# A change to a kernel

A Trainium2 kernel in raw Bass for eight cores. Each change is traced through the code before it is run; then its result is given, and at the end why.

## The inputs

From the reference program:

~~~python
kernel_name = 'mk_adaln_d2_jaxref_r8_2eeb36'
~~~

The reference program's inputs, by name, type and shape, before any split over the cores:

~~~text
L0_attn_x: float32 [16, 512, 128]
L0_attn_Wq: float32 [128, 512]
L0_attn_Wk: float32 [128, 512]
L0_attn_Wv: float32 [128, 512]
L0_attn_Wout: float32 [512, 128]
L0_attn_bout: float32 [128]
L0_ffn_w_gate: float32 [128, 8]
L0_ffn_w_expert: float32 [128, 128]
L0_ffn_b_expert: float32 [128]
L0_c: float32 [16, 128]
L0_wmod: float32 [128, 768]
L1_attn_Wq: float32 [128, 128]
L1_attn_Wk: float32 [128, 128]
L1_attn_Wv: float32 [128, 128]
L1_attn_bias_table: float32 [255, 16]
L1_attn_ln_gamma: float32 [128]
L1_attn_ln_beta: float32 [128]
L1_ffn_w_router: float32 [128, 8]
L1_ffn_w_gating: float32 [128, 8]
L1_ffn_w_gate: float32 [8, 128, 512]
L1_ffn_w_up: float32 [8, 128, 512]
L1_ffn_w_down: float32 [8, 512, 128]
L1_c: float32 [16, 128]
L1_wmod: float32 [128, 768]
~~~

## The kernel

This version passes the check below. Parts that the changes do not touch are left out, as marked.

~~~python
import numpy as np
import concourse.bass as bass
from concourse import mybir
from concourse.alu_op_type import AluOpType as ALU
from contextlib import ExitStack
F32 = mybir.dt.float32
F32R = mybir.dt.float32r
I32 = mybir.dt.int32
ACT = mybir.ActivationFunctionType
X = mybir.AxisListType.X
CORES = 8
BATCHES, S, D = 16, 512, 128
# ... lines 13 to 16 left out
P = 128
NC = S // P
EPS = 1e-5
H0, DH0 = 8, 64
PAIRS = H0 // 2
# ... lines 22 to 25 left out
G, HG = 4, 4
# ... lines 27 to 36 left out
def path_steps(total):
# ... lines 38 to 69 left out
    for s in (("load",), ("init", 0), ("ln", 0), ("lnb", 0), ("init", 1), ("ht", 0), ("scb",),
              ("proj0", 0), ("v0", 0), ("v0", 1), ("gates",), ("xp",)):
        add(0, *s)
    for i in range(4):
        add(0, "max0", 0, i)
    add(0, "proj0", 1)
    add(0, "init", 2)
    add(0, "mt0", 0)
    for k in range(total):
        for p in range(PAIRS):
            maxima, turned = ahead(k, p)
            prev = (k, p - 1) if p else (k - 1, PAIRS - 1)
            for jc in range(NC):
# ... lines 83 to 92 left out
                if k == 0 and (p, jc) in ((1, 0), (2, 0)):
                    add(0, "init", 2 + p)
                if jc == 1 and prev[0] >= 0:
                    add(prev[0], "z0", prev[1])
                if jc == 1 and 0 < PAIRS * k + p <= E1:
                    add(k, "expert", PAIRS * k + p - 1)
# ... lines 99 to 117 left out
        for jc in range(NC):
# ... lines 119 to 166 left out
def mixture_steps(k):
    steps = []
    for n in range(NF + 2):
        if n < NF:
            steps.append((k, ("gu", n)))
        if n >= 2:
            steps.append((k, ("down", n - 2)))
    return steps
UNITS = {"gates", "ht", "v0", "proj0", "max0", "mt0", "sc0", "z0", "out0", "gate0", "pos", "v1", "tv",
         "proj1", "max1", "mt1", "sc1", "d1", "nat", "route", "gu", "count", "full"}
SIDE = {"gates", "mt0", "z0", "out0", "count", "full", "pos"}
# ... lines 178 to 181 left out
        self.path, self.k, self.col = path, k, path.cols[k]
# ... lines 183 to 189 left out
        self.slot, self.before, last, n = {}, {}, [None] * (NU + 1), 0
# ... lines 191 to 203 left out
    def __init__(self, sem, per, early, base=0):
        self.sem, self.per, self.early, self.base = sem, per, early, base
    def at(self, path, batch, n=0):
        assert -self.per <= n < self.per
        if n < 0:
            batch, n = batch - 1, n + self.per
        if batch < 0:
            return self.base
        has = self.early if path.prefix(batch) else self.per
        before = sum(self.early if path.prefix(k) else self.per for k in range(batch))
        return self.base + before + min(n + 1, has)
class Chain:
    def __init__(self, sem):
        self.sem, self.n = sem, 0
# ... lines 218 to 220 left out
def build_program(nc, x, cT, wmod, wqkv0, wout0, bout0, wg0, we0, be0, wqk1, wv1T, table, t_last,
                  gamma, beta, wr1, wgu1, wd1, counted, out):
    ctx = ExitStack()
    with ctx:
        def sb(name, shape, dt=F32):
            return ctx.enter_context(nc.sbuf_tensor(name, shape, dt))
        def sem(name):
            return ctx.enter_context(nc.semaphore(name))
        def signal(name, per, early, base=0):
            return Signal(sem(name), per, early, base)
# ... lines 231 to 243 left out
        wgate = sb("wgate", [P, 2, 2, D])
        ident = sb("ident", [P, P])
# ... lines 246 to 252 stand in the diff
        gam = sb("gam", [P, D])
        bet = sb("bet", [P, D])
# ... lines 255 to 263 left out
        shift = sb("shift", [P, NC])
        nrm = sb("nrm", [P, NC, D])
# ... lines 266 to 279 stand in the diff
        sm3 = sb("sm3", [P, NC, E1])
# ... lines 281 to 287 stand in the diff
        hs = sb("hs", [P, NH, S])
        th = sb("th", [P, 2, S])
# ... lines 290 to 297 stand in the diff
        rz0 = th[:, 0, :]
        rzb = th[:, 1, :]
# ... lines 300 to 316 left out
        ring = [ctx.enter_context(nc.psum_tensor(f"ring{u}", [P, 2, S], F32)) for u in range(NU)]
        O = ctx.enter_context(nc.psum_tensor("O", [P, S], F32))
        side = ctx.enter_context(nc.psum_tensor("Y", [P, 1, S], F32))
# ... lines 320 to 329 left out
        s_rows = sem("selector_rows_written")
        s_ffn = sem("loaded_ffn")
# ... lines 332 to 339 stand in the diff
        s_modc = sem("mod_columns")
# ... lines 341 to 366 left out
        down_ps = signal("down_ps", NF, 0)
# ... lines 368 to 374 stand in the diff
        oc0_up = signal("oc0_up", PAIRS, PAIRS)
# ... lines 376 to 378 left out
        hi1_up = signal("hi1_up", 2 * G, 0)
# ... lines 380 to 385 left out
        gates_up = signal("gates_up", 1, 1)
# ... lines 387 to 393 stand in the diff
        o0_up = signal("o0_up", PAIRS, PAIRS)
# ... lines 395 to 420 left out
        km_up = signal("km_up", HG * G, 0)
        g1_up = signal("g1_up", 1, 0)
        xb_up = signal("xb_up", 1, 0)
# ... lines 424 to 430 stand in the diff
            if k == "gates":
                return gates_up, 0
            if k == "ht":
                return (h32_up[s[1]]), 0
# ... lines 435 to 441 stand in the diff
                return m0_up, s[1]
# ... lines 443 to 475 left out
        def run(eng, parts, chains=()):
            def walk(path, steps):
                for k, step in steps:
                    if step[0] in parts:
                        parts[step[0]](path.batches[k], *step[1:])
            walk(SHORT, SHORT.steps[:JOINED])
            counts = [c.n for c in chains]
            eng.wait_ge(flag_up.sem, flag_up.at(SHORT, EARLY - 1))
            with eng.If(eng.value_load(flag[0:1, 0:1], min_val=0, max_val=1) > 0):
                walk(LONG, LONG.steps[JOINED:])
            with eng.Else():
                for c, n in zip(chains, counts):
                    c.n = n
                walk(SHORT, SHORT.steps[JOINED:])
        def unit(ph, *s):
            return ring[ph.path.slot[ph.k, s]]
# ... lines 492 to 499 left out
        w0_parts = [slice(H0 * DH0 * q, H0 * DH0 * (q + 1)) for q in range(3)]
        def as32(ap):
            return ap.bitcast(F32)
# ... lines 503 to 506 left out
        def _(sp):
            xv = x.rearrange("b (c p) d -> b p c d", p=P)
            ov = out.rearrange("b (c p) d -> b p c d", p=P)
            sp.dma_start(craw, cT).then_inc(s_c, 16)
            sp.dma_start(xin[:, :, :], xv[0]).then_inc(x_in.sem, 16)
            for l in range(2):
                sp.dma_start(rawm.rearrange("p (l k) d -> p l k d", l=2)[:, :, 2 * l:2 * l + 2, :],
                             wmod[:, :, 3 * l:3 * l + 2, :]).then_inc(s_mod, 16)
            sp.dma_start(raw0, wqkv0).then_inc(s_wq, 16)
            for k in range(2):
                sp.dma_start(wgate[:, :, k, :], wmod[:, :, 2 + 3 * k, :]).then_inc(s_wgate, 16)
            sp.dma_start(bo[:, :], bout0.partition_broadcast(P)).then_inc(s_bo, 16)
            def init(ph, n):
                if n == 2:
                    sp.dma_start(raw1, wqk1).then_inc(s_w1, 16)
                    sp.wait_ge(s_tab, 1)
                    sp.dma_start(rawt[:, P:P + TAB], table).then_inc(s_tabx, 16)
                    for dst, src in ((wo[:, :, :], wout0.rearrange("(a p) d -> p a d", p=P)),
# ... lines 525 to 529 left out
                        sp.dma_start(dst, src).then_inc(s_small, 16)
                if n == 4:
                    sp.wait_ge(s_tab, 2)
                    sp.dma_start(tabx, rawt).then_inc(stored.sem, 16)
                    sp.wait_ge(stored.sem, 16)
                    sp.dma_start(biasd[:, :, :], bass.AP(tensor=tabx.tensor, offset=0,
                                                         ap=[[1, P], [384, H1], [1, 2 * P]])).then_inc(s_tabx, 16)
            def expert(ph, e):
                sp.dma_start(wgu[:, e, :, :], wgu1[:, e, :, :]).then_inc(s_ffn, 16)
                sp.dma_start(wd[:, e, :, :], wd1[:, e, :, :]).then_inc(s_ffn, 16)
            def load(ph):
                if ph.k == 0:
                    return
# ... lines 543 to 558 stand in the diff
                        rows = slice(2 * i, 2 * i + 2)
                        sp.wait_ge(fout_up.sem, fout_up.at(ph.path, ph.k, i))
# ... lines 561 to 567 stand in the diff
            pool.memset(upper[:, :], 1.0).then_inc(s_gconst, 1)
            pool.memset(mask[:, :], 1.0).then_inc(s_gconst, 1)
            pool.wait_ge(s_gconst, 3)
            pool.affine_select(out=ident[:, :], in_=ident[:, :], compare_op=ALU.not_equal, fill=1.0,
                               base=0, pattern=[[-1, P]], channel_multiplier=1).then_inc(s_gconst, 1)
            pool.affine_select(out=upper[:, :], in_=upper[:, :], compare_op=ALU.is_ge, fill=0.0,
                               base=0, pattern=[[1, P]], channel_multiplier=-1).then_inc(s_gconst, 1)
            for qd in range(3):
                for lo in (True, False):
                    mk = mask[QR * qd:QR * qd + QR, :]
                    pool.affine_select(out=mk, in_=mk, compare_op=ALU.is_ge, fill=0.0,
                                       base=0 if lo else DH1 - 1, pattern=[[-DH1 if lo else DH1, HG]],
                                       channel_multiplier=1 if lo else -1).then_inc(s_gconst, 1)
                    pool.wait_ge(s_gconst, 6 + 2 * qd + (not lo))
            pool.memset(neghalf[:, :], -0.5).then_inc(s_gconst, 1)
# ... lines 583 to 588 stand in the diff
                if ph.k == 0:
                    pool.wait_ge(s_silu, 2)
                pool.tensor_copy(scb, sT[:, :, ph.col:ph.col + 1].broadcast_to([P, 2, P])).then_inc(scb_up.sem, 1)
            def xp(ph):
# ... lines 593 to 599 left out
                pool.tensor_tensor(xres[:, ph.par, :, :], xin[:, :, :], gbo.unsqueeze(1).broadcast_to([P, NC, D]),
# ... lines 601 to 620 left out
            def v1(ph):
# ... lines 622 to 629 left out
                pool.tensor_tensor(vt.rearrange("p c (h m) -> p c h m", h=H1), V1[:, :, :, 0:DH1],
                                   tlast[:, :].unsqueeze(1).unsqueeze(3).broadcast_to([P, NC, H1, DH1]),
                                   ALU.mult).then_inc(vt_up.sem, 1)
            def tv_step(ph):
# ... lines 634 to 638 left out
                pool.tensor_tensor(xres[:, ph.par, :, :], xres[:, ph.par, :, :],
                                   gbeta.unsqueeze(1).broadcast_to([P, NC, D]), ALU.add
                                   ).then_inc(xb_up.sem, 1)
# ... lines 642 to 649 stand in the diff
            def gu(ph, n):
# ... lines 651 to 657 stand in the diff
                [pool_a])
        @block.scalar
        def _(act):
            ID, EXP, TANH, COPY = ACT.Identity, ACT.Exp, ACT.Tanh, ACT.Copy
            act.wait_ge(s_c, 16)
# ... lines 663 to 680 stand in the diff
                if t == l == 0:
                    act.wait_ge(s_modc, 2)
# ... lines 683 to 693 left out
            def v0(ph, i):
                act.wait_ge(v0_ps.sem, v0_ps.at(ph.path, ph.k, i))
                act.wait_ge(pv0_ps.sem, pv0_ps.at(ph.path, ph.k, -1))
# ... lines 697 to 712 stand in the diff
                if p or t:
                    k, q = (t, p - 1) if p else (t - 1, PAIRS - 1)
                    act.wait_ge(pv0_ps.sem, pv0_ps.at(ph.path, k, NC * q + jc))
                    act.wait_ge(ps0_up.sem, ps0_up.at(ph.path, k, 3 * q + max(jc - 1, 0)))
                act.activation(Pt[:, jc, :, :], unit(ph, "sc0", p, jc)[:, :, :], EXP,
                               scale=SCALE0).then_inc(p0_up.sem, 1)
            def pv0(ph, p, jc):
# ... lines 720 to 725 left out
                act.activation(pairs_out[q % len(pairs_out)], O[:, :], COPY).then_inc(oc0_up.sem, 1)
            def z0(ph, p):
                act.wait_ge(z0_ps.sem, z0_ps.at(ph.path, ph.k, p))
                act.wait_ge(o0_up.sem, o0_up.at(ph.path, ph.k, p - 1))
                act.activation(rz0, unit(ph, "z0", p)[:, 0, :], COPY).then_inc(zc_up.sem, 1)
            def zt_step(ph, p):
                act.wait_ge(rz_up.sem, rz_up.at(ph.path, ph.k, p))
                act.activation(rzb.rearrange("p (b c) -> p b c", c=QR),
                               rzs[:, :].unsqueeze(2).broadcast_to([P, S // QR, QR]), COPY).then_inc(rzb_up.sem, 1)
# ... lines 735 to 737 left out
            def v1(ph):
# ... lines 739 to 745 left out
                u = unit(ph, "v1")
                act.activation(V1[:, :, :, 0:DH1], u[:, 0, :].rearrange("p (c h m) -> p c h m", c=NC, h=H1),
                               COPY).then_inc(v1_up.sem, 1)
            def tv_step(ph):
                act.wait_ge(tv_ps.sem, tv_ps.at(ph.path, ph.k))
                act.activation(tv[1 - ph.first], unit(ph, "tv")[:, 0, 0:D], COPY).then_inc(tv_up.sem, 1)
            def proj1(ph, g):
                t = ph.k
                act.wait_ge(proj1_ps.sem, proj1_ps.at(ph.path, t, g))
# ... lines 755 to 761 stand in the diff
            def sc1(ph, g, jc, hp):
                t, n = ph.k, 2 * (NC * g + jc) + hp
# ... lines 764 to 769 left out
                act.activation(Pt[:, n % 4, :, :], unit(ph, "sc1", g, jc, hp)[:, :, :], EXP,
                               scale=SCALE1).then_inc(p1_up.sem, 1)
            def d1(ph, g):
# ... lines 773 to 776 left out
                act.activation(OT[g % 2][:, 0:S], O[:, :], COPY).then_inc(ot1_up.sem, 1)
                act.wait_ge(d1_ps.sem, d1_ps.at(ph.path, t, g))
                act.activation(OT[g % 2][:, S:S + 2 * P], unit(ph, "d1", g)[:, 0, 2 * P - 1::-1], COPY).then_inc(ot1_up.sem, 1)
# ... lines 780 to 787 left out
            def gu(ph, n):
# ... lines 789 to 792 left out
                act.activation(hs[:, turn(ph, n), :], unit(ph, "gu", n)[:, 1, :], COPY, scale=0.5)
                if n >= 2 or not ph.first:
                    act.wait_ge(hs_up.sem, hs_up.at(ph.path, f, n - 2))
                act.activation(th[:, n % 2, :], unit(ph, "gu", n)[:, 0, :], TANH, scale=0.5).then_inc(th_up.sem, 1)
                for b, m in pieces(ph, n):
                    hi_parts(b, m)
            def hi_parts(ph, m):
# ... lines 800 to 804 left out
                act.activation(ws[:, i, 0, :, :], wgu[:, e, :, q * 256:(q + 1) * 256], COPY
                               ).then_inc(wshi_up.sem, 1)
            run(act, {"init": init, "weights": weights, "lnb": lnb, "ht": ht, "v0": v0, "proj0": proj0, "mt0": mt0, "sc0": sc0,
                    "pv0": pv0, "z0": z0, "zt": zt_step, "gate0": gate0, "v1": v1,
                      "tv": tv_step, "proj1": proj1, "mt1": mt1, "sc1": sc1, "d1": d1, "route": route, "gu": gu})
# ... lines 810 to 823 stand in the diff
                    dve.tensor_copy(modc[:, 0::2, :], mp[:, 0::2, :]).then_inc(s_modc, 1)
                    dve.tensor_scalar(modc[:, 1::2, :], mp[:, 1::2, :], 1.0, None, ALU.add).then_inc(s_modc, 1)
                    for done, q in enumerate(w0_parts, 1):
                        dve.wait_ge(s_whi, done)
                        dve.tensor_tensor(w0[:, 1, q], raw0[:, q], as32(w0[:, 0, q]), ALU.subtract).then_inc(s_w0, 1)
                if n == 3:
                    dve.wait_ge(s_w1, 16)
                    for k in range(2):
                        r = (raw1[:, k, :].rearrange("p (g m) -> p g m", g=G).unsqueeze(2)
                             .broadcast_to([P, G, 3, QR]))
                        dve.tensor_copy(w1[:, 0, k, :, :, :], r).then_inc(s_wsp, 1)
                        dve.wait_ge(s_wsp, 1 + 2 * k)
                        dve.tensor_tensor(w1[:, 1, k, :, :, :], r, as32(w1[:, 0, k, :, :, :]), ALU.subtract
# ... lines 837 to 840 left out
                    dve.tensor_scalar(rawt[:, P:P + TAB], rawt[:, P:P + TAB], t0, None, ALU.subtract
                                      ).then_inc(s_tab, 1)
            A = dve_a
            def gates_step(ph):
                t, n = ph.k, 1 if ph.prefix else 4
                dve.wait_ge(gates_ps.sem, gates_ps.at(ph.path, t))
                gp = unit(ph, "gates")[:, 0, 0:n * D].rearrange("p (k d) -> p k d", k=n)
                g, hv = gates[:, ph.par, 0:n, :], half[:, 0:n, :]
                dve.tensor_scalar(hv, gp, 0.0, 0.5, ALU.is_ge, ALU.subtract).then_inc(A.sem, A.add())
# ... lines 850 to 868 left out
            def lnb(ph, n):
# ... lines 870 to 873 left out
                for c in range(NC):
                    i = dve.tensor_scalar(nrm[:, c, :], src[:, c, :], mv[:, c, 0:1], rstd[:, c:c + 1],
                                          ALU.subtract, ALU.mult)
                i.then_inc(nrm_up[n].sem, 1)
            def ht(ph, l):
                if l == 1:
                    return
                to = hT if l < 3 else fTs[1 - ph.first]
# ... lines 882 to 903 stand in the diff
                dve.wait_ge(zc_up.sem, zc_up.at(ph.path, t, p))
# ... lines 905 to 915 left out
            def wide(g):
                return g.unsqueeze(1).broadcast_to([P, NC, D])
            def out0(ph):
# ... lines 919 to 921 left out
                y = unit(ph, "out0")[:, 0, :].rearrange("p (c d) -> p c d", c=NC)
# ... lines 923 to 927 left out
            def w8(ap):
                return ap.unsqueeze(2).broadcast_to([P, NC, E0])
            def gate0(ph):
                t = ph.k
                dve.wait_ge(gate0_ps.sem, gate0_ps.at(ph.path, t))
                lg = unit(ph, "gate0")[:, 0, 0:NC * E0].rearrange("p (c e) -> p c e", c=NC)
# ... lines 934 to 940 left out
                y = unit(ph, "gate0")[:, 1, :].rearrange("p (c d) -> p c d", c=NC)
                dve.tensor_tensor(nrm[:, :, :], y, wide(gates[:, ph.par, 1, :]), ALU.mult).then_inc(y0_up.sem, 1)
                dve.wait_ge(e0_up.sem, e0_up.at(ph.path, t))
                dve.tensor_reduce(sc4[:, 2, :], sm2[:, :, 0, :], X, ALU.add).then_inc(A.sem, A.add())
                dve.wait_ge(A.sem, A.n)
                dve.reciprocal(sc4[:, 3, :], sc4[:, 2, :]).then_inc(A.sem, A.add())
            def choose(lg, t):
                dve.tensor_reduce(sc4[:, 0, :], lg, X, ALU.max).then_inc(A.sem, A.add())
                dve.wait_ge(A.sem, A.n)
                dve.tensor_tensor(sm[:, :, 0, :], lg, w8(sc4[:, 0, :]), ALU.subtract).then_inc(d0_up.sem, 1)
                dve.wait_ge(d0_up.sem, d0_up.at(*t))
                dve.scalar_tensor_tensor(sm3[:, :, :], sm[:, :, 0, :], 0.0,
                                         rev[:, :].unsqueeze(1).broadcast_to([P, NC, E0]),
                                         ALU.is_equal, ALU.mult).then_inc(A.sem, A.add())
                dve.wait_ge(A.sem, A.n)
                dve.tensor_reduce(sc4[:, 1, :], sm3[:, :, :], X, ALU.max).then_inc(A.sem, A.add())
# ... lines 957 to 959 left out
            def count(ph):
# ... lines 961 to 964 left out
                u = unit(ph, "count")
                choose(u[:, 0, 0:NC * E0].rearrange("p (c e) -> p c e", c=NC), (ph.path, t))
                dve.tensor_reduce(cs[:, 1, :], oh[:, :, :].rearrange("p c e -> p e c"), X, ALU.add).then_inc(A.sem, A.add())
# ... lines 968 to 970 left out
            def full(ph):
                dve.wait_ge(full_ps.sem, full_ps.at(ph.path, ph.k))
                dve.tensor_reduce(sc4[:, 0, 0:1], unit(ph, "full")[:, 0, 0:E0], X, ALU.min).then_inc(A.sem, A.add())
# ... lines 974 to 976 left out
            def pos(ph):
                t, xr = ph.k, xres[:, ph.par, :, :]
                dve.wait_ge(pos_ps.sem, pos_ps.at(ph.path, t))
                ps = unit(ph, "pos")[:, 0, 0:NC * E0].rearrange("p (c e) -> p c e", c=NC)
# ... lines 981 to 984 left out
                dve.tensor_reduce(sc4[:, 4, :], sm3[:, :, :], X, ALU.add).then_inc(A.sem, A.add())
# ... lines 986 to 994 left out
            def proj1(ph, g):
                t = ph.k
                u = unit(ph, "proj1", g)
                dve.wait_ge(hi1_up.sem, hi1_up.at(ph.path, t, 2 * g))
                dve.tensor_tensor(X1[g % 2][32:64, :], u[32:64, 0, :], as32(X1[g % 2][32:64, :]), ALU.subtract
                                  ).then_inc(lo1_up.sem, 1)
                dve.wait_ge(hi1_up.sem, hi1_up.at(ph.path, t, 2 * g + 1))
                dve.tensor_tensor(ks[64:96, :], u[64:96, 1, :], as32(ks[64:96, :]), ALU.subtract
                                  ).then_inc(lo1_up.sem, 1)
            def max1(ph, g, k):
# ... lines 1005 to 1007 left out
                dve.tensor_reduce(nm1[:, g % 2, 2 * half:2 * half + 2, h], unit(ph, "max1", g, k)[:, :, :], X,
                                  ALU.max, negate=True).then_inc(max1_up.sem, 1)
            def nat(ph, g):
                t = ph.k
                dve.wait_ge(nat_ps.sem, nat_ps.at(ph.path, t, g))
                u = unit(ph, "nat", g)
                o = u[:, 0, :].rearrange("p (c q m) -> p c q m", c=NC, q=HG)
                d = u[:, 1, 0:2 * P].rearrange("p (c q m) -> p c q m", c=2, q=HG)
                a = att[:, :, QR * g:QR * g + QR].rearrange("p c (q m) -> p c q m", q=HG)
                dve.reciprocal(rz1[:, :, :], o[:, :, :, DH1]).then_inc(A.sem, A.add())
                dve.wait_ge(A.sem, A.n)
                dve.tensor_tensor(a, o[:, :, :, 0:DH1],
                                  rz1[:, :, :].unsqueeze(3).broadcast_to([P, NC, HG, DH1]), ALU.mult).then_inc(A.sem, A.add())
# ... lines 1021 to 1039 left out
            def route(ph):
                t = ph.k
                dve.wait_ge(route_ps.sem, route_ps.at(ph.path, t))
                lg = unit(ph, "route")[:, 0, 0:NC * 2 * E1].rearrange("p (c k e) -> p (c k) e", c=NC, k=2)
                d = sm[:, :, :, :].rearrange("p c k e -> p (c k) e")
                dve.tensor_reduce(sc4[:, 0:2, :].rearrange("p a c -> p (a c)"), lg, X, ALU.max).then_inc(A.sem, A.add())
                dve.wait_ge(A.sem, A.n)
                dve.tensor_tensor(d, lg, sc4[:, 0:2, :].rearrange("p a c -> p (a c)").unsqueeze(2)
                                  .broadcast_to([P, 2 * NC, E1]), ALU.subtract).then_inc(rt_up.sem, 1)
                dve.wait_ge(er_up.sem, er_up.at(ph.path, t, 1))
                s2 = sc4[:, 2:4, :].rearrange("p a c -> p (a c)")
                dve.tensor_reduce(s2, sm2[:, :, :, :].rearrange("p c k e -> p (c k) e"), X, ALU.add).then_inc(A.sem, A.add())
# ... lines 1052 to 1060 left out
                dve.tensor_reduce(sc4[:, 5, :], sm3[:, :, :], X, ALU.add).then_inc(A.sem, A.add())
# ... lines 1062 to 1067 left out
            def lo_parts(ph, m):
# ... lines 1069 to 1071 left out
                dve.tensor_tensor(ws[:, i, 1, :, :], wgu[:, e, :, q * 256:(q + 1) * 256],
                                   as32(ws[:, i, 0, :, :]), ALU.subtract).then_inc(ws_up.sem, 1)
            def gu(ph, n):
                f = ph.k
                dve.wait_ge(th_up.sem, th_up.at(ph.path, f, n))
                dve.scalar_tensor_tensor(th[:, n % 2, :], th[:, n % 2, :], 1.0, unit(ph, "gu", n)[:, 0, :],
# ... lines 1078 to 1080 left out
            def down(ph, n):
# ... lines 1082 to 1106 left out
                for c in range(NC):
                    i = dve.scalar_tensor_tensor(vt[:, c, :], ys[:, c, :], w[:, c, e:e + 1], gates[:, ph.par, 3, :],
                                                 ALU.mult, ALU.mult)
                    if c % 2:
                        half_out, done = slice(c - 1, c + 1), (last_up if c < NC - 1 else acc_up)
# ... lines 1112 to 1116 left out
            run(dve, {"init": init, "gates": gates_step, "ln": ln, "lnb": lnb, "norm1": norm1, "ht": ht, "proj0": proj0,
                    "max0": max0, "zt": zt_step, "rz0": rz0_step,
                      "out0": out0, "gate0": gate0, "count": count, "full": full, "pos": pos, "proj1": proj1,
                      "max1": max1, "nat": nat, "weights": lo_parts, "post1": post1, "route": route, "gu": gu, "down": down}, [dve_a])
        @block.tensor
        def _(pe):
            def mm(o, lhsT, rhs, start=True, stop=True, **k):
                return pe.matmul(o, lhsT, rhs, start=start, stop=stop, **k)
            pe.wait_ge(s_const, 1)
            for _ in range(WARM):
                mm(O[:, 0:P], ones[:, :], ones[:, :])
            pe.wait_ge(s_silu, 2)
            pe.wait_ge(s_mod, 32)
            mp = side[:, 0, 0:8 * B].rearrange("p (k b) -> p k b", k=8)
            for k in range(8):
# ... lines 1132 to 1138 stand in the diff
                if ph.path.before[use] is not None:
                    k, prev = ph.path.before[use]
# ... lines 1141 to 1143 left out
            def split3(o, w_hi, w_lo, m_hi, m_lo):
                mm(o, w_hi, m_hi, stop=False)
                mm(o, w_lo, m_hi, start=False, stop=False)
                return mm(o, w_hi, m_lo, start=False)
            def gates_step(ph):
# ... lines 1149 to 1152 left out
                if ph.prefix:
                    i = mm(u[:, 0, 0:D], scb[:, 0, :], wgate[:, 0, 0, :])
                else:
                    for l in range(2):
                        i = mm(u[:, 0, 256 * l:256 * l + 256], scb[:, l, :],
                               wgate[:, l, :, :].rearrange("p k d -> p (k d)"))
                i.then_inc(gates_ps.sem, 1)
            def ht(ph, l):
# ... lines 1161 to 1163 left out
                for c in range(NC):
                    i = pe.transpose(u[:, 0, c * P:(c + 1) * P], nrm[:, c, :], ident[:, :])
# ... lines 1166 to 1177 left out
            def proj0(ph, p):
                t = ph.k
                if t == p == 0:
                    pe.wait_ge(s_w0, 2)
                u = claim(ph, "proj0", p)
                pe.wait_ge(hhi_up[0].sem, hhi_up[0].at(ph.path, t))
                cols = [slice(512 * k + 128 * p, 512 * k + 128 * p + 128) for k in range(2)]
                for k in range(2):
                    mm(u[:, k, :], w0[:, 0, cols[k]], hT[:, 0, :], stop=False)
                    mm(u[:, k, :], w0[:, 1, cols[k]], hT[:, 0, :], start=False, stop=False)
                pe.wait_ge(hlo_up[0].sem, hlo_up[0].at(ph.path, t))
                for k in range(2):
                    i = mm(u[:, k, :], w0[:, 0, cols[k]], hT[:, 1, :], start=False)
                i.then_inc(proj0_ps.sem, 1)
# ... lines 1192 to 1222 stand in the diff
                pe.wait_ge(p0_up.sem, p0_up.at(ph.path, t, NC * p + jc))
                if p == 0:
# ... lines 1225 to 1227 left out
                for h in range(2):
                    i = mm(O[64 * h:64 * h + 64, :], V[:, jc, 128 * p + 64 * h:128 * p + 64 * h + 64],
                           Pt[:, jc, h, :], start=jc == 0, stop=jc == NC - 1)
                i.then_inc(pv0_ps.sem, 1)
            def z0(ph, p):
# ... lines 1233 to 1235 left out
                for h in range(2):
                    i = mm(u[64 * h:64 * h + 64, 0, :], ones[:, 0:64], PS[:, h, :])
                i.then_inc(z0_ps.sem, 1)
            def out0(ph):
# ... lines 1240 to 1243 left out
                for p in range(PAIRS):
                    o = pairs_out[(PAIRS * t + p) % len(pairs_out)]
                    pe.wait_ge(o0_up.sem, o0_up.at(ph.path, t, p))
                    for c in range(NC):
                        i = mm(u[:, 0, c * P:(c + 1) * P], o[:, c * P:(c + 1) * P], wo[:, p, :],
# ... lines 1249 to 1251 left out
            def gate0(ph):
# ... lines 1253 to 1255 left out
                for c in range(NC):
                    mm(u[:, 0, c * E0:(c + 1) * E0], h32[:, c * P:(c + 1) * P], wg[:, :])
                for c in range(NC):
                    mm(u[:, 1, c * P:(c + 1) * P], ones[0:1, :], be[0:1, :], stop=False)
                    i = mm(u[:, 1, c * P:(c + 1) * P], h32[:, c * P:(c + 1) * P], we[:, :], start=False)
                i.then_inc(gate0_ps.sem, 1)
            def count(ph):
# ... lines 1263 to 1265 left out
                for c in range(NC):
                    i = mm(u[:, 0, c * E0:(c + 1) * E0], h32[:, c * P:(c + 1) * P], wg[:, :])
                i.then_inc(gate0_ps.sem, 1)
            def full(ph):
                u = claim(ph, "full")
                pe.wait_ge(counts_up.sem, counts_up.at(ph.path, ph.k))
                mm(u[:, 0, 0:E0], ones[:, :], cs[:, 0, :]).then_inc(full_ps.sem, 1)
            def pos(ph):
# ... lines 1274 to 1276 left out
                mm(u[:, 0, 0:NC * E0], upper[:, :], oh[:, :, :].rearrange("p c e -> p (c e)"), stop=False)
                mm(u[:, 0, 0:NC * E0], ones[:, :], cs[:, :, :].rearrange("p c e -> p (c e)"), start=False
                   ).then_inc(pos_ps.sem, 1)
            def v1(ph):
                u = claim(ph, "v1")
                pe.wait_ge(h32_up[2].sem, h32_up[2].at(ph.path, ph.k))
                for c in range(NC):
                    i = mm(u[:, 0, c * P:(c + 1) * P], h32[:, c * P:(c + 1) * P], wv[:, :])
                i.then_inc(v1_ps.sem, 1)
            def tv_step(ph):
                u = claim(ph, "tv")
                pe.wait_ge(vt_up.sem, vt_up.at(ph.path, ph.k))
                for c in range(NC):
                    i = mm(u[:, 0, 0:D], ones[:, :], vt[:, c, :], start=c == 0, stop=c == NC - 1)
                i.then_inc(tv_ps.sem, 1)
            def proj1(ph, g):
# ... lines 1293 to 1299 stand in the diff
                    w_hi = w1[:, 0, k, g, :, :].rearrange("p a m -> p (a m)")
# ... lines 1301 to 1303 left out
            def max1(ph, g, k):
# ... lines 1305 to 1308 left out
                pe.wait_ge(km_up.sem, km_up.at(ph.path, t, HG * g + h))
                for j in range(2):
                    c = 2 * half + j
                    i = mm(u[:, j, :], X1[b][0:96, c * P:(c + 1) * P], K1[b][0:96, h, :])
                i.then_inc(max1_ps.sem, 1)
            def mt1(ph, g):
                u = claim(ph, "mt1", g)
                pe.wait_ge(max1_up.sem, max1_up.at(ph.path, ph.k, 8 * g + 7))
                for c in range(NC):
                    i = pe.transpose(u[0:4, 0, c * P:(c + 1) * P], nm1[:, g % 2, c, :], ident[:, :])
                i.then_inc(mt1_ps.sem, 1)
            def sc1(ph, g, jc, hp):
# ... lines 1321 to 1323 left out
                for i2 in range(2):
                    i = mm(u[:, i2, :], K1[b][:, 2 * hp + i2, jc * P:(jc + 1) * P], X1[b][:, :])
                i.then_inc(sc1_ps.sem, 1)
            def pv1(ph, g, jc):
# ... lines 1328 to 1336 left out
                for h in range(HG):
                    i = mm(O[QR * h:QR * h + QR, :], V1[:, jc, HG * g + h, :], Pt[:, (n + h // 2) % 4, h % 2, :],
                           start=jc == 0, stop=jc == NC - 1)
                i.then_inc(pv1_ps.sem, 1)
            def d1(ph, g):
# ... lines 1342 to 1345 left out
                for h in range(HG):
                    hh = HG * g + h
                    r = slice(QR * h, QR * h + QR)
                    mm(u[r, 0, 0:2 * P], V1[:, 3, hh, :], biasd[:, hh, :], stop=False)
                    i = mm(u[r, 0, P:2 * P], V1[:, 2, hh, :], biasd[:, hh, 0:P], start=False)
                i.then_inc(d1_ps.sem, 1)
            def nat(ph, g):
# ... lines 1353 to 1355 left out
                for c in range(6):
                    i = pe.transpose(u[:, c // NC, (c % NC) * P:(c % NC + 1) * P],
                                     OT[g % 2][:, c * P:(c + 1) * P], ident[:, :])
                i.then_inc(nat_ps.sem, 1)
            def route(ph):
                u = claim(ph, "route")
                pe.wait_ge(h32_up[3].sem, h32_up[3].at(ph.path, ph.k))
                for c in range(NC):
                    i = mm(u[:, 0, 16 * c:16 * c + 16], h32[:, c * P:(c + 1) * P],
# ... lines 1365 to 1377 left out
            def down(ph, n):
# ... lines 1379 to 1388 left out
                for c in range(NC):
                    i = mm(products(ph, e)[:, c, :], hs[:, turn(ph, n), c * P:(c + 1) * P], wd[:, e, fc, :],
                           start=fc == 0 and c == 0, stop=fc == FC - 1 and c == NC - 1, skip_group_check=True)
                i.then_inc(down_ps.sem, 1)
            run(pe, {"gates": gates_step, "ht": ht, "v0": v0, "proj0": proj0, "max0": max0, "mt0": mt0,
                     "sc0": sc0, "pv0": pv0, "z0": z0, "out0": out0, "gate0": gate0, "count": count, "full": full,
                     "pos": pos, "v1": v1, "tv": tv_step, "proj1": proj1, "max1": max1, "mt1": mt1, "sc1": sc1, "pv1": pv1,
                     "d1": d1, "nat": nat, "route": route, "gu": gu, "down": down})
def kernel(L0_attn_x, L0_attn_Wq, L0_attn_Wk, L0_attn_Wv, L0_attn_Wout, L0_attn_bout, L0_ffn_w_gate,
# ... lines 1398 to 1435 left out
    out = nc.dram_tensor("out", (OWN, S, D), F32, kind="ExternalOutput").ap()
# ... lines 1437 to 1439 left out
~~~

## The check

Each version is built for the chip and then run in the instruction-level simulator with its race detector on. The run must end, and the outputs must be finite and agree with the reference within bounds. A version can fail by a data race, a semaphore race, a deadlock, NaN or inf, wrong values, a read of memory that it has not written, or a refusal by the build. The simulator fills memory that was never written with NaN and refuses most reads of bytes that still belong to an earlier tile.

## Change 1, to the kernel above

~~~diff
--- before.py
+++ after.py
@@ -246,7 +246,7 @@
         upper = sb("upper", [P, P])
         ones = sb("ones", [P, P])
         rev = sb("rev", [P, E0])
-        mask = sb("mask", [96, HG])
+        mask = sb("mask", [P, HG])
         neghalf = sb("neghalf", [P, NC])
         sT = sb("sT", [P, 2, B])
         modc = sb("modc", [P, 8, B])
@@ -266,14 +266,17 @@
         h32 = sb("h32", [P, S])
         hT = sb("hT", [P, 2, S], F32R)
         xres = sb("xres", [P, 2, NC, D])
-        qk = sb("qk", [P, 2, 4, 2, S], F32R)
+        qk = sb("qk", [P, 2, 2, 2, S], F32R)
+        mrow = sb("mrow", [P, 2, S], F32R)
+        onesr = sb("onesr", [P, P], F32R)
+        xs = sb("xs", [P, 2, S], F32R)
         V = sb("V", [P, NC, H0 * DH0])
         Pt = sb("Pt", [P, NC, 2, S])
         PS = sb("PS", [P, 2, S])
         oT = sb("oT", [P, PAIRS, S])
         att = sb("att", [P, NC, D])
         rzs = sb("rzs", [P, S // QR])
-        nm0 = sb("nm0", [P, 2, NC, 2])
+        nm0 = sb("nm0", [P, NC, P])
         nm1 = sb("nm1", [P, 2, NC, HG])
         sm = sb("sm", [P, NC, 2, E1])
         sm2 = sb("sm2", [P, NC, 2, E1])
@@ -281,7 +284,7 @@
         sc4 = sb("sc4", [P, 8, NC])
         cs = sb("cs", [P, NC, E0])
         oh = sb("oh", [P, NC, E0])
-        ks = sb("ks", [96, S], F32R)
+        ks = sb("ks", [P, S], F32R)
         rz1 = sb("rz1", [P, NC, HG])
         fT = sb("fT", [P, 2, S], F32R)
         cw = sb("cw", [P, 2, NC, E1])
@@ -290,8 +293,8 @@
         acc = sb("acc", [P, NC, D])
         ws = sb("ws", [P, 2, 2, 2, FF // 2], F32R)
         V1 = V[:, :, :].rearrange("p c (h m) -> p c h m", h=H1)
-        X1 = [qk[:, i, 0, 0, :] for i in range(2)]
-        K1 = [qk[:, i, 2:4, :, :].rearrange("p a b n -> p (a b) n") for i in range(2)]
+        X1 = [xs[:, i, :] for i in range(2)]
+        K1 = [qk[:, i, :, :, :].rearrange("p a b n -> p (a b) n") for i in range(2)]
         OT = [oT[:, 0:2, :].rearrange("p a n -> p (a n)")[:, 0:S + 2 * P],
               oT[:, 2:4, :].rearrange("p a n -> p (a n)")[:, 0:S + 2 * P]]
         pairs_out = [hs[:, 0, :], hs[:, 1, :], oT[:, 2, :], oT[:, 3, :], oT[:, 0, :], oT[:, 1, :]]
@@ -332,8 +335,8 @@
         s_tab = sem("loaded_table")
         s_tabx = sem("table_spread")
         s_const = sem("constants")
+        s_ones0 = sem("rounded_ones")
         s_gconst = sem("pool_constants")
-        s_sel = sem("selector_rows")
         s_th = sem("tanh_c")
         s_silu = sem("silu_c")
         s_pm = sem("mod_products")
@@ -368,7 +371,7 @@
         h32_up = {n: signal(f"h32_up{n}", 1, int(n < 2)) for n in range(4)}
         hhi_up = {n: signal(f"hhi_up{n}", 1, int(n < 2)) for n in (0, 2, 3)}
         v0_up = signal("v0_up", 2, 2)
-        hi0_up = signal("hi0_up", 4 * PAIRS, 4 * PAIRS)
+        hi0_up = signal("hi0_up", PAIRS, PAIRS)
         m0_up = signal("m0_up", PAIRS, PAIRS)
         p0_up = signal("p0_up", NC * PAIRS, NC * PAIRS)
         zc_up = signal("zc_up", PAIRS, PAIRS)
@@ -387,7 +390,7 @@
         ve_up = {n: signal(f"ve_up{n}", 1, int(n < 2)) for n in range(5)}
         nrm_up = {n: signal(f"nrm_up{n}", 1, int(n < 2)) for n in range(5)}
         hlo_up = {n: signal(f"hlo_up{n}", 1, int(n < 2)) for n in (0, 2, 3)}
-        lo0_up = signal("lo0_up", 4 * PAIRS, 4 * PAIRS)
+        lo0_up = signal("lo0_up", PAIRS, PAIRS)
         max0_up = signal("max0_up", 4 * PAIRS, 4 * PAIRS)
         rz_up = signal("rz_up", PAIRS, PAIRS)
         rzb_up = signal("rzb_up", PAIRS, PAIRS)
@@ -424,7 +427,6 @@
         ws_up = signal("ws_up", 2 * E1, 0)
         pool_a = Chain(sem("pool_a"))
         x_in = signal("x_in", 16, 16)
-        dup0 = [[signal(f"dup0_{i}{h}", 32 * PAIRS // 2, 32 * PAIRS // 2) for h in range(2)] for i in range(2)]
         stored = signal("stored", 32, 0, 16)
         def freed_by(s):
             k = s[0]
@@ -435,7 +437,7 @@
             if k == "v0":
                 return v0_up, s[1]
             if k == "proj0":
-                return lo0_up, 4 * s[1] + 3
+                return lo0_up, s[1]
             if k == "max0":
                 return max0_up, 4 * s[1] + s[2]
             if k == "mt0":
@@ -543,16 +545,6 @@
                 sp.wait_ge(nrm_up[0].sem, nrm_up[0].at(ph.path, ph.k - 1))
                 sp.wait_ge(xp_up.sem, xp_up.at(ph.path, ph.k - 1))
                 sp.dma_start(xin[:, :, :], xv[ph.col]).then_inc(x_in.sem, 16)
-            def proj0(ph, p):
-                t, i = ph.k, p % 2
-                for h in range(2):
-                    r, o = (slice(0, 64), slice(64, 128)) if h == 0 else (slice(64, 128), slice(0, 64))
-                    sp.wait_ge(hi0_up.sem, hi0_up.at(ph.path, t, 4 * p + h))
-                    sp.dma_start(as32(qk[0:64, i, 2, h, :]), as32(qk[r, i, 0, h, :])
-                                 ).then_inc(dup0[i][h].sem, 16)
-                    sp.wait_ge(hi0_up.sem, hi0_up.at(ph.path, t, 4 * p + 2 + h))
-                    sp.dma_start(as32(qk[o, i, 1, h, :]), as32(qk[r, i, 1, h, :])
-                                 ).then_inc(dup0[i][h].sem, 16)
             def down(ph, n):
                 if n == NF - 1:
                     for i in range(2):
@@ -561,7 +553,7 @@
                         sp.dma_start(ov[ph.col - BEFORE][:, rows, :], acc[:, rows, :]).then_inc(stored.sem, 16)
                     if ph.last:
                         sp.wait_ge(stored.sem, 16 + 32 * OWN)
-            run(sp, {"init": init, "expert": expert, "load": load, "proj0": proj0, "down": down})
+            run(sp, {"init": init, "expert": expert, "load": load, "down": down})
         @block.gpsimd
         def _(pool):
             pool.memset(ident[:, :], 0.0).then_inc(s_gconst, 1)
@@ -583,6 +575,7 @@
             for e in range(E0):
                 pool.memset(rev[:, e:e + 1], float(E0 - e)).then_inc(s_gconst, 1)
             pool.memset(cs[:, 0, :], 0.0).then_inc(s_gconst, 1)
+            pool.memset(nm0[:, :, :], 0.0).then_inc(s_gconst, 1)
             pool.memset(rawt, 0.0).then_inc(s_tab, 1)
             def scb_step(ph):
                 pool.wait_ge(gates_ps.sem, gates_ps.at(ph.path, ph.k, -1))
@@ -642,8 +635,9 @@
             def proj1(ph, g):
                 t = ph.k
                 pool.wait_ge(lo1_up.sem, lo1_up.at(ph.path, t, 2 * g + 1))
+                pool.wait_ge(s_rows, 2)
                 for h in range(HG):
-                    pool.tensor_scalar(K1[g % 2][0:96, h, :], as32(ks[:, :]), mask[:, h:h + 1], 1.0,
+                    pool.tensor_scalar(K1[g % 2][:, h, :], as32(ks[:, :]), mask[:, h:h + 1], 1.0,
                                        ALU.mult, ALU.mult).then_inc(km_up.sem, 1)
             def post1(ph):
                 ln(ph, 3)
@@ -651,7 +645,7 @@
                 pool.wait_ge(gs_up.sem, gs_up.at(ph.path, ph.k, n))
                 pool.tensor_tensor(hs[:, turn(ph, n), :], hs[:, turn(ph, n), :], th[:, n % 2, :], ALU.mult
                                    ).then_inc(hs_up.sem, 1)
-            pool.wait_ge(s_gconst, 21)
+            pool.wait_ge(s_gconst, 22)
             run(pool, {"scb": scb_step, "xp": xp, "ln": ln,
                     "sum0": sum0, "v1": v1,
                        "tv": tv_step, "proj1": proj1, "post1": post1, "gu": gu},
@@ -663,18 +657,12 @@
             act.activation(cth, craw, TANH, scale=0.5).then_inc(s_th, 1)
             def init(ph, n):
                 if n == 0:
-                    act.wait_ge(s_gconst, 4)
-                    for i in range(2):
-                        act.activation(qk[64:96, i, 3, :, :], ident[64:96, 64:66].unsqueeze(2)
-                                       .broadcast_to([32, 2, S]), COPY).then_inc(s_rows, 1)
+                    act.wait_ge(s_const, 1)
+                    act.activation(onesr[:, :], ones[:, :], COPY).then_inc(s_ones0, 1)
                 if n == 1:
                     act.wait_ge(s_wq, 16)
                     for q in w0_parts:
                         act.activation(w0[:, 0, q], raw0[:, q], COPY).then_inc(s_whi, 1)
-                if n >= 3:
-                    for i in (n - 3,):
-                        act.activation(K1[i][96:128, :, :], ident[96:128, 96:96 + HG].unsqueeze(2)
-                                       .broadcast_to([32, HG, S]), COPY).then_inc(s_rows, 1)
             def ht(ph, l):
                 t, u, col = ph.k, unit(ph, "ht", l), ph.col
                 act.wait_ge(ht_ps[l].sem, ht_ps[l].at(ph.path, t))
@@ -697,16 +685,10 @@
                 act.activation(V[:, 2 * i:2 * i + 2, :], unit(ph, "v0", i)[:, :, :], COPY).then_inc(v0_up.sem, 1)
             def proj0(ph, p):
                 act.wait_ge(proj0_ps.sem, proj0_ps.at(ph.path, ph.k, p))
-                u, i = unit(ph, "proj0", p), p % 2
-                for k in range(2):
-                    for h in range(2):
-                        r = slice(64 * h, 64 * h + 64)
-                        act.activation(qk[r, i, k, h, :], u[r, k, :], COPY).then_inc(hi0_up.sem, 1)
+                act.activation(qk[:, p % 2, 0, :, :], unit(ph, "proj0", p)[:, :, :], COPY).then_inc(hi0_up.sem, 1)
             def mt0(ph, p):
                 act.wait_ge(mt0_ps.sem, mt0_ps.at(ph.path, ph.k, p))
-                u = unit(ph, "mt0", p)
-                act.activation(qk[64:66, p % 2, 2, :, :], u[0:2, 0, :].unsqueeze(1).broadcast_to([2, 2, S]),
-                               COPY).then_inc(m0_up.sem, 1)
+                act.activation(mrow[:, p % 2, :], unit(ph, "mt0", p)[:, 0, :], COPY).then_inc(m0_up.sem, 1)
             def sc0(ph, p, jc):
                 t = ph.k
                 act.wait_ge(sc0_ps.sem, sc0_ps.at(ph.path, t, NC * p + jc))
@@ -755,7 +737,7 @@
                 u = unit(ph, "proj1", g)
                 act.activation(X1[g % 2][0:96, :], u[0:96, 0, :], COPY).then_inc(hi1_up.sem, 1)
                 act.wait_ge(km_up.sem, km_up.at(ph.path, t, HG * g - 1))
-                act.activation(ks[:, :], u[0:96, 1, :], COPY).then_inc(hi1_up.sem, 1)
+                act.activation(ks[0:96, :], u[0:96, 1, :], COPY).then_inc(hi1_up.sem, 1)
             def mt1(ph, g):
                 act.wait_ge(mt1_ps.sem, mt1_ps.at(ph.path, ph.k, g))
                 act.activation(X1[g % 2][96:100, :], unit(ph, "mt1", g)[0:4, 0, :], COPY).then_inc(m1_up.sem, 1)
@@ -810,14 +792,15 @@
         @block.vector
         def _(dve):
             dve.memset(ones[:, :], 1.0).then_inc(s_const, 1)
-            for i in range(2):
-                dve.memset(as32(qk[64:96, i, 2, :, :]), 0.0).then_inc(s_sel, 1)
             def init(ph, n):
                 if n == 0:
                     dve.wait_ge(s_th, 1)
                     dve.scalar_tensor_tensor(cth, cth, 1.0, craw, ALU.add, ALU.mult).then_inc(s_silu, 1)
                     dve.wait_ge(s_silu, 1)
                     dve.tensor_scalar(sT[:, :, :], cth, 0.5, None, ALU.mult).then_inc(s_silu, 1)
+                    dve.memset(as32(ks[96:128, :]), 1.0).then_inc(s_rows, 1)
+                    dve.wait_ge(s_gconst, 4)
+                    dve.tensor_copy(mask[96:128, :], ident[96:128, 96:96 + HG]).then_inc(s_rows, 1)
                 if n == 1:
                     dve.wait_ge(s_pm, 1)
                     mp = side[:, 0, 0:8 * B].rearrange("p (k b) -> p k b", k=8)
@@ -882,22 +865,14 @@
                 dve.wait_ge(h32_up[l].sem, h32_up[l].at(ph.path, ph.k))
                 dve.tensor_tensor(to[:, 1, :], h32[:, :], as32(to[:, 0, :]), ALU.subtract).then_inc(hlo_up[l].sem, 1)
             def proj0(ph, p):
-                t, i = ph.k, p % 2
-                u = unit(ph, "proj0", p)
-                for h in range(2):
-                    r, o = (slice(0, 64), slice(64, 128)) if h == 0 else (slice(64, 128), slice(0, 64))
-                    dve.wait_ge(hi0_up.sem, hi0_up.at(ph.path, t, 4 * p + h))
-                    dve.tensor_tensor(qk[o, i, 0, h, :], u[r, 0, :], as32(qk[r, i, 0, h, :]), ALU.subtract
-                                      ).then_inc(lo0_up.sem, 1)
-                for h in range(2):
-                    r = slice(64 * h, 64 * h + 64)
-                    dve.wait_ge(hi0_up.sem, hi0_up.at(ph.path, t, 4 * p + 2 + h))
-                    dve.tensor_tensor(qk[0:64, i, 3, h, :], u[r, 1, :], as32(qk[r, i, 1, h, :]), ALU.subtract
-                                      ).then_inc(lo0_up.sem, 1)
+                i = p % 2
+                dve.wait_ge(hi0_up.sem, hi0_up.at(ph.path, ph.k, p))
+                dve.tensor_tensor(qk[:, i, 1, :, :], unit(ph, "proj0", p)[:, :, :], as32(qk[:, i, 0, :, :]),
+                                  ALU.subtract).then_inc(lo0_up.sem, 1)
             def max0(ph, p, k):
                 t = ph.k
                 dve.wait_ge(max0_ps.sem, max0_ps.at(ph.path, t, 4 * p + k))
-                dve.tensor_reduce(nm0[:, p % 2, k, :], unit(ph, "max0", p, k)[:, :, :], X,
+                dve.tensor_reduce(nm0[:, k, 0:65:64], unit(ph, "max0", p, k)[:, :, :], X,
                                   ALU.max, negate=True).then_inc(max0_up.sem, 1)
             def zt_step(ph, p):
                 t = ph.k
@@ -1132,7 +1107,7 @@
                 i = mm(mp[:, k, :], rawm[:, k, :], sT[:, k // 4, :])
             i.then_inc(s_pm, 1)
             pe.wait_ge(s_modc, 2)
-            pe.wait_ge(s_gconst, 21)
+            pe.wait_ge(s_gconst, 22)
             pe.wait_ge(s_const, 1)
             def claim(ph, *s):
                 use = ph.k, s
@@ -1192,31 +1167,32 @@
             def max0(ph, p, k):
                 t, b = ph.k, p % 2
                 u = claim(ph, "max0", p, k)
-                pe.wait_ge(hi0_up.sem, hi0_up.at(ph.path, t, 4 * p + 3))
+                pe.wait_ge(hi0_up.sem, hi0_up.at(ph.path, t, p))
                 for h in range(2):
                     r = slice(64 * h, 64 * h + 64)
-                    i = mm(u[:, h, :], qk[r, b, 0, h, k * P:(k + 1) * P], qk[r, b, 1, h, :])
+                    i = mm(u[:, h, :], qk[r, b, 0, 0, k * P:(k + 1) * P], qk[r, b, 0, 1, :])
                 i.then_inc(max0_ps.sem, 1)
             def mt0(ph, p):
                 u = claim(ph, "mt0", p)
                 pe.wait_ge(max0_up.sem, max0_up.at(ph.path, ph.k, 4 * p + 3))
                 for c in range(NC):
-                    i = pe.transpose(u[0:2, 0, c * P:(c + 1) * P], nm0[:, p % 2, c, :], ident[:, :])
+                    i = pe.transpose(u[:, 0, c * P:(c + 1) * P], nm0[:, c, :], ident[:, :])
                 i.then_inc(mt0_ps.sem, 1)
             def sc0(ph, p, jc):
                 t, b = ph.k, p % 2
                 if t == p == jc == 0:
-                    pe.wait_ge(s_sel, 2)
-                    pe.wait_ge(s_rows, 2)
+                    pe.wait_ge(s_ones0, 1)
                 u = claim(ph, "sc0", p, jc)
                 pe.wait_ge(m0_up.sem, m0_up.at(ph.path, t, p))
-                pe.wait_ge(lo0_up.sem, lo0_up.at(ph.path, t, 4 * p + 3))
+                pe.wait_ge(lo0_up.sem, lo0_up.at(ph.path, t, p))
+                c = slice(jc * P, (jc + 1) * P)
+                for kl, ql in ((0, 0), (0, 1), (1, 0)):
+                    for h in range(2):
+                        r = slice(64 * h, 64 * h + 64)
+                        mm(u[:, h, :], qk[r, b, kl, 1, c], qk[r, b, ql, 0, :], start=kl == ql, stop=False)
                 for h in range(2):
-                    pe.wait_ge(dup0[b][h].sem, dup0[b][h].at(ph.path, t, 32 * (p // 2) + 31))
-                for h in range(2):
-                    c = slice(jc * P, (jc + 1) * P)
-                    mm(u[:, h, :], qk[:, b, 1, h, c], qk[:, b, 0, h, :], stop=False)
-                    i = mm(u[:, h, :], qk[0:96, b, 3, h, c], qk[0:96, b, 2, h, :], start=False)
+                    r = slice(64 * h, 64 * h + 64)
+                    i = mm(u[:, h, :], onesr[r, :], mrow[r, b, :], start=False)
                 i.then_inc(sc0_ps.sem, 1)
             def pv0(ph, p, jc):
                 t = ph.k
@@ -1293,7 +1269,6 @@
                 t = ph.k
                 if ph.first and g == 0:
                     pe.wait_ge(s_wsp, 4)
-                    pe.wait_ge(s_rows, 4)
                 u = claim(ph, "proj1", g)
                 pe.wait_ge(hlo_up[2].sem, hlo_up[2].at(ph.path, t))
                 for k in range(2):
~~~

### Trace

1. The diff, in order.
   - `mask` grows from 96 to 128 partitions.
   - `qk` shrinks from 4 to 2 planes. New buffers are `mrow`, `onesr` and `xs`.
   - `nm0` becomes `[P, NC, P]`, and `ks` becomes 128 partitions.
   - `X1` moves from `qk` to `xs`, and `K1` moves to qk planes 0 and 1.
   - `s_sel` goes, `s_ones0` arrives, and `hi0_up`/`lo0_up` count `PAIRS` each.
   - `dup0` and the SP `proj0` DMAs are removed.
   - Pool zeroes `nm0`, so `s_gconst` ends at 22. Pool `proj1` covers all partitions and waits on `s_rows` 2.
   - ACT writes `onesr` and no longer writes selector rows. Its `proj0` and `mt0` write whole tiles.
   - DVE sets `ks[96:128]` and `mask[96:128]`. Its `proj0` is one subtract, and `max0` writes columns 0 and 64.
   - PE: `max0`, `mt0` and `sc0` are rewritten, and the wait on `s_rows` 4 is dropped.

2. Space. Per partition, `qk` goes from 2·4·2·512·4 = 32768 bytes to 16384. `mrow` and `xs` add 4096 each, `onesr` 512, `nm0` 2048 − 64 = 1984 and `mask` nothing per partition. The total falls by 5696 bytes, so the change does not run out of SBUF.

3. Pool constants. Does the count still come to what PE waits for? Three memsets give 3, the two selects 5, the six mask selects 11, `neghalf` 12, the eight `rev` columns 20, `cs` 21 and `nm0` 22. Both waits say 22. PE passes 22 before any step, and DVE's first `max0` follows a PE product, so the zeroes are in place before columns 0 and 64 are written.

4. Mask rows 96:128. Can the DVE copy collide with Pool? `pool.wait_ge(s_gconst, 3)` requires all three memsets before the first select, and DVE waits for 4. The later mask selects touch only `QR * qd` for qd = 0, 1, 2, which is partitions 0 to 95. The 4th increment comes from the `ident` select ahead of the `upper` one on the Pool queue, the same value the removed ACT wait used for `ident`. Disjoint rows and that wait close it.

5. Scores of layer 0. For `p=0, jc=0` the pairs are (0,0), (0,1), (1,0). `start=kl == ql` is true only for (0,0), so it gives hi·hi, then k_hi·q_lo, then k_lo·q_hi. Head 0 writes `u[:, 0, :]` and head 1 writes `u[:, 1, :]`, which are 2 KiB apart and hence two banks. The Trainium skill's PSUM page warns of two row tiles meeting in one bank and quadrant; here each row tile keeps its own bank through all four products.

6. The maximum row. `nm0[:, k, 0:65:64]` names columns 0 and 64, a count of 2 that matches the two-bank reduction. The transpose puts them on rows 0 and 64, with zero rows between. `onesr[r, :]` against `mrow[r, b, :]` over 64 rows adds the negated maximum. `onesr` is written after `s_const` 1 and guarded by `s_ones0` 1.

7. Single-buffered `nm0`. Could `max0` of pair 1 overwrite it while `mt0` of pair 0 still reads? The printed prologue issues `("mt0", 0)` after the four maxima of pair 0. DVE writes pair 1 only after `max0_ps` of pair 1, and PE matmuls complete in program order, so the transposes queued earlier are done. The placement of later pairs lies in left-out lines of `path_steps`, so this leaves a small open risk.

8. Semaphore indices. `hi0_up` and `lo0_up` get one increment per pair. The reads use `p`, and `freed_by` returns `lo0_up, s[1]`. DVE's subtract waits for the ACT copy and reads the same unit, so its completion frees both uses. Nothing printed still waits on `dup0` or `s_sel`.

9. K1 of layer 1. Pool computes `K1[g % 2][:, h, :]` from 128 rows of `ks`. Rows 0:96 come from ACT and DVE (64:96 is the low part). Rows 96:128 are 1.0 from the memset, and the mask there is the identity slice: for h=0 only row 96 is 1, for h=3 only row 99. Rows 100:128 of `K1` are therefore 0. `s_rows` 2 covers the memset and the copy. The product `[128, 512]` is the same as the removed selector rows plus masked keys.

10. X1 under its new name. Who writes each partition of `xs[:, i, :]` before PE reads it? ACT `proj1` writes `X1[g % 2][0:96, :]`. DVE `proj1` rewrites rows 32:64. ACT `mt1` writes `X1[g % 2][96:100, :]` from `u[0:4, 0, :]`. Rows 100 to 127 have no printed writer. The diff adds no memset of `xs`, and no unchanged line can name a buffer that is new here.

11. Did the former version fill those rows? There `X1` was `qk[:, i, 0, 0, :]`, and layer 0's `proj0` wrote both partition halves of that plane (hi on `r`, lo on `o`), all 128 rows. Rows 100:128 thus held finite leftovers, which zero rows of `K1` cancelled. Under `xs` those leftovers do not exist.

12. Does a read reach them? `max1` slices `[0:96]`, so it is clean. `sc1` is `mm(u[:, i2, :], K1[b][:, 2 * hp + i2, jc * P:(jc + 1) * P], X1[b][:, :])`, with K = 128. At g=0, jc=0, hp=0, every output column sums over rows 100 to 127, which are 0 times the NaN fill, hence NaN. The same holds for b=1 at g=1 and for the last group g=3, as no later step writes those rows. ACT's `EXP` then puts NaN in `Pt`, and `pv1` carries it into `O` and `OT`, on into `att`. Left-out lines could write through the alias `X1`, but the old code had no need for that, as step 11 shows.

13. K1 sharing qk planes. Can the `K1` write of `proj1` overwrite the planes while layer 0's `sc0` still reads them? It waits through `lo1_up` for `proj1_ps`, a PE completion that follows any `sc0` queued before it, and the old `X1` shared plane 0 in the same way. The exact interleave is in left-out lines; nothing printed breaks it.

14. Weighing. The possible ordering faults of steps 7 and 13 depend on unseen placement. The unwritten rows of step 12 are met on every schedule, at the first layer-1 score product. The root is a never-written operand, and the fill makes it appear as NaN in that product. The forecast is a NaN failure, with the never-written read as the nearest alternative label.

Verdict before the run: it produces NaN or inf (chance of passing: 6 in 100).

### Result

The version read memory that it had not written, or went out of bounds.

~~~text
RuntimeError: Attempt to read data for sbuf tensor xs (id: 47) accessed memory that's partially uninitialized
~~~

## Trying a fix

Steps 10 to 12 found this fault. The tensor `xs` in the message is the new home of `X1`, whose rows 100:128 have no printed writer although `sc1` reads all 128. The simulator refused the uninitialized read outright, so the predicted NaN never formed.

~~~diff
--- before.py
+++ after.py
@@ -636,5 +636,5 @@
                 t = ph.k
                 pool.wait_ge(lo1_up.sem, lo1_up.at(ph.path, t, 2 * g + 1))
-                pool.wait_ge(s_rows, 2)
+                pool.wait_ge(s_rows, 3)
                 for h in range(HG):
                     pool.tensor_scalar(K1[g % 2][:, h, :], as32(ks[:, :]), mask[:, h:h + 1], 1.0,
@@ -800,4 +800,5 @@
                     dve.tensor_scalar(sT[:, :, :], cth, 0.5, None, ALU.mult).then_inc(s_silu, 1)
                     dve.memset(as32(ks[96:128, :]), 1.0).then_inc(s_rows, 1)
+                    dve.memset(as32(xs[96:128, :, :]), 0.0).then_inc(s_rows, 1)
                     dve.wait_ge(s_gconst, 4)
                     dve.tensor_copy(mask[96:128, :], ident[96:128, 96:96 + HG]).then_inc(s_rows, 1)
~~~

The memset fills rows 96:128 of both `xs` planes before `mt1` replaces rows 96:100. `s_rows` now ends at 3, Pool waits for 3, and `km_up` carries that order through PE `max1` to `mt1` and `sc1`. No space is added. The main risk left is a fault hidden until now: an ordering race on single-buffered `nm0` or on `K1` sharing the `qk` planes, both resting on left-out schedule lines. A pass is more likely. Chance of passing: 77 in 100.

The patched version passed the check.

The pass confirms that `xs` lacked a writer; the arrangements the forecast feared, single-buffered `nm0` and `K1` in the `qk` planes, also passed the race detector, though not run on a chip. The memset cures the fault and gives up no part of the change. Its wait of 3 was not tested apart from it. Slicing both operands of `sc1` to rows 0:100 looks like another place to mend, untested.

## Why change 1 failed

The rule is the checker's: an operand of a plain matmul may not be read where its memory was never written, even if the other operand holds zeros there. Before the change, layer 0's `proj0` wrote both partition halves of the `qk` plane that `X1` named, so the spare rows held finite values.

On a chip (not run) the rows hold whatever was left there. Zero times a finite leftover is harmless, zero times NaN or inf is not.

The trace in hindsight. The trace reached the real cause, but the outcome it expected was not the one reported. Steps 10 to 12 decided it.

Step 14 is false in "the fill makes it appear as NaN in that product", and so is step 12 in "hence NaN": the run stopped at a refused read and reported no NaN. Step 12's chain through `EXP` to `att` was therefore never reached.

The byte sum (5696 less) and the Pool count of 22 hold on recount. Steps 7 and 13 rested on left-out lines of the step order. The failing run does not settle them; the patched version keeps both arrangements and passed in the simulator.

To carry over. When an operand alias moves from a shared buffer to a new one, list the writers of every partition that the widest read covers. Rows cancelled by zeros in the other operand of a plain matmul still need a writer, and for such a read, as in `sc1`, the first thing to fail in the simulator is the unwritten read itself, before any NaN spreads.
